# A change to a kernel

A Trainium2 kernel in raw Bass. Each change is traced through the code before it is run; then its result is given, and at the end why.

## The inputs

From the reference program:

~~~python
kernel_name = 'mk_decoder_postln_d1_seqx_r4_299f48'
~~~

The reference program's inputs, by name, type and shape:

~~~text
x: float32 [8, 512, 256]
ctx_1024: float32 [8, 64, 256]
L0_attn_ln_g: float32 [256]
L0_attn_ln_b: float32 [256]
L0_attn_W_in: float32 [1024, 256]
L0_attn_conv_w: float32 [512, 4]
L0_attn_conv_b: float32 [512]
L0_attn_W_x: float32 [48, 512]
L0_attn_W_dt: float32 [512, 16]
L0_attn_dt_bias: float32 [512]
L0_attn_A_log: float32 [512, 16]
L0_attn_D: float32 [512]
L0_attn_W_out: float32 [256, 512]
L0_xattn_Wq: float32 [256, 256]
L0_xattn_Wk: float32 [256, 256]
L0_xattn_Wv: float32 [256, 256]
L0_xattn_gru_wih: float32 [768, 256]
L0_xattn_gru_whh: float32 [768, 256]
L0_xattn_gru_bih: float32 [768]
L0_xattn_gru_bhh: float32 [768]
L0_xattn_slot_norm_w: float32 [256]
L0_xattn_input_norm_w: float32 [256]
L0_ffn_W_fc: float32 [1024, 256]
L0_ffn_W_proj: float32 [256, 1024]
~~~

## The kernel

This version passes the check below. Parts that the changes do not touch are left out, as marked.

~~~python
from contextlib import ExitStack
import concourse.bass as bass
from concourse import mybir
F32 = mybir.dt.float32
BF16 = mybir.dt.bfloat16
ALU = mybir.AluOpType
ACT = mybir.ActivationFunctionType
AX = mybir.AxisListType
P = 128
BATCH, L, E = 8, 512, 256
DIN, NS, DTR, KC = 512, 16, 16, 4
M = 64
F = 4 * E
NI = 3
ET, DT, FT, TT = E // P, DIN // P, F // P, L // P
BC = 2 * NS
PAIRS = NS // 2
GROUPS = DT * PAIRS
LAG = 2
SCALE = float(E) ** -0.5
LN_EPS, RMS_EPS = 1e-5, 1e-6
BETA, THRESHOLD, STEPS = 0.9, 1.0, 5
HR = 3
LN_EXP = "natural_log_exp_and_others"
COLS = {}
_at = 0
for _name, _n in (("conv_w", DT * KC), ("conv_b", DT), ("dt_bias", DT), ("A_log", DT * NS), ("D", DT),
                  ("bih", 6), ("bhh", 6), ("slot_w", ET), ("input_w", ET), ("ln_g", ET), ("ln_b", ET)):
    COLS[_name] = slice(_at, _at + _n)
    _at += _n
NCOLS = _at
COUNTS = """
next_stat next_aggr next_ve next_rs next_norm next_full xnT_ready u_full pre_full upad_zero uacc_ready conv_step uth_ready u_ready
z_full zth_ready sz_ready bc_split dtin_ready sp_abs sp_exp sp_ln dt_ready dtu_ready da_zero yt_ready yback_full
cb_full cb_ready bcb_full da_ready mul_done scan_done hc_done hsum_done ypost_done yz_done
op_half op_full res_done post_stat post_aggr post_ve post_rs post_norm post_full hT_loaded
c_sq c_ve c_rs c_norm x_full pnT_ready g_ready vw_ready sq_ready lnss_done rsb_done sc_done mx_done nmx_done ex_done
rz_done an0_done lnv_done rt_done eps_done newton_done an_done trz_ready nh_ready v1_done v2_done n_ready d_done e_done h_done
xs_done x2_stat x2_aggr x2_ve x2_rs x2_norm x2T_ready
f_full unit_read f_sq fd_full spike x2_kept out_res out_stat out_aggr out_ve out_rs out_norm
xin_load xres_load ctx_load out_store
""".split()
def decoder_layer(nc, x, ctx_in, cols_d, w_inT, w_xT, w_dtT, w_outT, wq_d, wk_d, wv_d, wihT, whhT, w_fcT, w_prT, out):
    with ExitStack() as ctx:
        def sb(name, shape, dt=F32):
            return ctx.enter_context(nc.sbuf_tensor(name, shape, dt))
        def ps(name, shape):
            return ctx.enter_context(nc.psum_tensor(name, shape, F32))
        w_in = sb("w_in", [P, ET, 2 * DIN])
        w_x = sb("w_x", [P, DT, DTR + 3 * BC])
        w_dt = sb("w_dt", [3 * BC + DTR, DIN])[3 * BC:, :]
        w_out = sb("w_out", [P, DT, E])
        whh = sb("whh", [P, ET, 3 * E])
        wvih = sb("wvih", [P, ET, 3 * E])
        mqk = sb("mqk", [P, ET, E])
# ... lines 56 to 83 left out
        sz = sb("sz", [P, DT, L])
        dt = sb("dt", [P, DT, L])
        dtu = sb("dtu", [P, DT, L])
        cb = sb("cb", [P, NS, L])
        bcs = sb("bcs", [3 * BC, L], BF16)
        x1 = sb("x1", [P, TT, E])
        hT = sb("hT", [P, ET, L])
        x2 = sb("x2", [P, TT, E])
        x2_old = sb("x2_old", [P, TT, E])
        x2T = sb("x2T", [P, ET, L])
        xs = sb("xs", [P, 4, 2 * L])
        tr, tz, nh, nn = (xs[:, j, :] for j in range(4))
        y_sb = sb("y_sb", [P, 2 * L])[:]
        reg_m = sb("reg_m", [P, 4 * L])
        mem, acc = reg_m[:, 0:2 * L], reg_m[:, 2 * L:4 * L]
        hid = reg_m[:].rearrange("p (f t) -> p f t", t=L)
        xres = mem.rearrange("p (i e) -> p i e", e=E)
        cnt = sb("cnt", [P, 2 * L], BF16)[:]
        sc = sb("sc", [M, L])
        an = sb("an", [M, L])
        rt = sb("rt", [M, L])
        gT = sb("gT", [P, ET, M])
        pnT = sb("pnT", [P, ET, M])
        vw = sb("vw", [M, 3 * E])
        ctxt = sb("ctxt", [M, E])
        small = sb("small", [M, 8])
        stats = {n: (sb(f"{n}_st", [P, TT, 6]), sb(f"{n}_mv", [P, TT, 2]), sb(f"{n}_var", [P, TT]),
                     sb(f"{n}_rstd", [P, TT])) for n in ("next", "post", "x2", "out")}
        pb = ps("pb", [P, 4, L])
        py = ps("py", [P, L])
        pc = ps("pc", [P, L])
        px = ps("px", [P, 2, L])
        def c_bank(n):
            return py[:] if n in (1, 3) else pc[:]
        def c_reads_before(n):
            return {2: 1, 3: 2, 4: 3}.get(n, n)
        z_banks = (pc[:], py[:], pb[:, 0, :], pb[:, 1, :])
        s = {n: ctx.enter_context(nc.semaphore(n)) for n in COUNTS}
        late_weights_in = ctx.enter_context(nc.semaphore("late_weights_in"))
        weights_in = ctx.enter_context(nc.semaphore("weights_in"))
        consts_done = ctx.enter_context(nc.semaphore("consts_done"))
        params_done = ctx.enter_context(nc.semaphore("params_done"))
        setup_full = ctx.enter_context(nc.semaphore("setup_full"))
        setup_copied = ctx.enter_context(nc.semaphore("setup_copied"))
        a_done = ctx.enter_context(nc.semaphore("a_done"))
        arrived = ctx.enter_context(nc.semaphore("arrived"))
        resumed = ctx.enter_context(nc.semaphore("resumed"))
        go = ctx.enter_context(nc.semaphore("go"))
        def col(name, j):
            return cols[:, COLS[name].start + j:COLS[name].start + j + 1]
        def tokens(dram, b):
            return dram[bass.ds(b, 1)].rearrange("a (i p) e -> (a p) i e", p=P)
        wq, wk, wv = (xs[:, 0:2, :].rearrange("p a (b t) -> p (a b) t", b=2)[:, j, :].rearrange("p (k n) -> p k n", k=ET) for j in range(3))
        wih = xs[:, 2:4, :].rearrange("p a t -> p (a t)")[:, 0:ET * 3 * E].rearrange("p (k n) -> p k n", k=ET)
        def k_rows(w):
            return w.rearrange("(k p) n -> p k n", p=P)
# ... lines 140 to 142 left out
        MERGE_SLOT = 10
        block = ctx.enter_context(nc.Block())
        def meet(eng, nxt):
            eng.drain().then_inc(arrived, 1)
            eng.wait_ge(go, nxt)
            eng.sem_inc(resumed, 1)
        def iterations(eng, body):
            for i in range(3):
                body(i, True, i >= 1, i >= 2, False)
            with eng.Fori(3, BATCH) as i:
                body(i, True, True, True, True)
            for i in range(BATCH, BATCH + 3):
                body(i, False, i == BATCH, i <= BATCH + 1, True)
        SLOTS = GROUPS + LAG + 1
        SPIKE_OPS = 2 + 3 * (STEPS - 1)
        def chunk_end(g):
            c, r = divmod(g - LAG, PAIRS)
            return c - 1 if 1 <= c <= DT and r == 0 else None
        plan = {}
        def place(position, *steps):
            plan.setdefault(position, []).extend(steps)
        def place_round(k, positions):
            parts = ([("sq", k)], [("norm", k)], [("score", k)], [("gate_h", k, 0)], [("soft", k)], [("colsum", k)], [("renorm", k)],
                     [("gate_x", k, 0), ("gate_h", k, 1), ("gate_x", k, 1)], [("gate_h", k, 2), ("gate_x", k, 2)],
                     [("gate_h", k, 3), ("gate_x", k, 3), ("cand_h", k, 0)],
                     [("cand_h", k, 1), ("cand_x", k, 0), ("cand_x", k, 1)], [("cand", k)], [("update", k)])
            for position, part in zip(positions, parts):
                place(position, *part)
        place("start", ("ctx", 0), ("spike", 0), ("ctx_norm",))
        place("z", ("ctx", 1), ("ctx", 2))
        place("u", ("ctx", 3))
        place("x", *(("spike", n) for n in range(1, 3)))
        place("dt", *(("spike", n) for n in range(3, 6)))
        for n in range(6, SPIKE_OPS):
            place(n - 6, ("spike", n))
        UPS = FT // 2
        units = [(half, *unit) for half in range(2) for unit in [("up", f) for f in range(UPS)] + [("down", i2) for i2 in range(TT)]]
        for position, (half, name, j) in zip((10, 11, 12, 13, 18, 19, 19, 20, 21, 22, 23, 24, 29, 30, 31, 32), units):
            place(position, (name, half, j))
        place_round(0, ("u", "x", "dt", "dt", *range(9)))
        place_round(1, (9, 9, 10, 10, *range(11, 20)))
        place_round(2, (20, 20, 21, 21, *range(22, 31)))
        place(1, ("sp_exp",))
        place(2, ("sp_ln",))
        for c in range(1, DT):
            place(2 * c + 1, ("dt", c))
        place(8, ("out_stats",))
        place(9, ("out_norm",))
        place(26, ("keep_x2",))
        place(27, ("next_stats",))
        place(31, ("final", 0))
        place(32, ("final", 1))
        place(33, ("final", 2), ("final", 3))
        SPIKE_STEPS, FFN_STEPS, MAMBA_STEPS = ("spike", "out_stats", "out_norm"), ("up", "down", "keep_x2"), ("next_stats", "sp_exp", "sp_ln", "dt")
        def reads_before(half, name, j):
            return half * (UPS + TT // 2) + (j if name == "up" else UPS + j // 2)
        def reads_before_slot(g):
            return sum(step[0] == "up" or (step[0] == "down" and step[2] % 2 == 1)
                       for position in range(g) for step in plan.get(position, ()))
        def chunks_back(g):
            return sum(chunk_end(position) is not None for position in range(g + 1))
        def take(position, slot_step, mamba, slots, ffn, spikes):
            for step in plan.get(position, ()):
                kind = step[0]
                if (spikes if kind in SPIKE_STEPS else ffn if kind in FFN_STEPS else mamba if kind in MAMBA_STEPS else slots):
                    if kind in ("up", "down"):
                        slot_step(*step, back=chunks_back(position) if mamba else 0, spikes=spikes, mamba=mamba)
                    else:
                        slot_step(*step, spikes=spikes, ffn=ffn)
        @block.sync
        def _(sp_):
            for dst, src in loads:
                sp_.dma_start(dst[:], src).then_inc(weights_in, 16)
            for dst, src in late_loads:
                sp_.dma_start(dst[:], src).then_inc(late_weights_in, 16)
            sp_.wait_ge(weights_in, 16 * len(loads))
            sp_.wait_ge(arrived, 4)
            sp_.sem_clear(range(s[COUNTS[0]].num, s[COUNTS[-1]].num + 1))
            sp_.sem_clear(arrived)
            sp_.sem_inc(go, 1)
            def body(i, mamba, slots, ffn, spikes):
                waits = []
                if mamba:
                    sp_.dma_start(xin[:], tokens(x, (i + 1) % BATCH)).then_inc(s["xin_load"], 16)
                    if slots:
                        sp_.wait_ge(s["pnT_ready"], 2)
                    sp_.dma_start(ctxt[:], ctx_in[bass.ds(i, 1)].rearrange("a m e -> (a m) e")).then_inc(s["ctx_load"], 16)
                    waits += ["xin_load", "ctx_load"]
                if spikes:
                    sp_.wait_ge(s["out_norm"], TT)
                    sp_.dma_start(tokens(out, i - 3), acc.rearrange("p (i e) -> p i e", e=E)).then_inc(s["out_store"], 16)
                    waits += ["out_store"]
                if mamba:
                    if ffn:
                        sp_.wait_ge(s["fd_full"], 2 * TT)
                    sp_.dma_start(xres, tokens(x, i)).then_inc(s["xres_load"], 16)
                    waits += ["xres_load"]
                for w in waits:
                    sp_.wait_ge(s[w], 16)
                sp_.wait_ge(arrived, 4)
                sp_.sem_clear(range(s[COUNTS[0]].num, s[COUNTS[-1]].num + 1))
                sp_.sem_clear(arrived)
                sp_.sem_inc(go, 1)
            iterations(sp_, body)
        @block.gpsimd
        def _(pool):
            pool.memset(ones[:], 1.0).then_inc(consts_done, 1)
            pool.memset(mhalf[:], -0.5).then_inc(consts_done, 1)
            pool.memset(rms_eps[:], RMS_EPS).then_inc(consts_done, 1)
            pool.memset(ident[:], 0.0).then_inc(consts_done, 1)
# ... lines 253 to 255 left out
            def rstd(name):
                pool.wait_ge(s[f"{name}_ve"], 1)
                pool.tensor_tensor(stats[name][3][:], stats[name][2][:], mhalf[:], ALU.pow).then_inc(s[f"{name}_rs"], 1)
            pool.memset(upad[:, :, 0:KC - 1], 0.0).then_inc(s["upad_zero"], 1)
            rstd("next")
            meet(pool, 1)
            def slot_step(step, k=0, j=0, back=0, ffn=False, spikes=False, mamba=False):
                if (step, k) == ("ctx", 0):
                    pool.wait_ge(s["c_ve"], 1)
                    pool.tensor_tensor(small[:, 2:3], small[:, 1:2], mhalf[0:M, 0:1], ALU.pow).then_inc(s["c_rs"], 1)
                elif step == "cand":
                    pool.wait_ge(s["n_ready"], ET * (k + 1))
                    pool.tensor_tensor(nh, hT[:].rearrange("p a t -> p (a t)"), nn, ALU.subtract).then_inc(s["d_done"], 1)
                elif (step, k) == ("final", 1):
                    rstd("x2")
                elif step == "out_stats":
                    rstd("out")
                elif step == "next_stats":
                    rstd("next")
                elif step == "dt":
                    step_size(k)
            def step_size(c):
                pool.wait_ge(s["sp_ln"], c + 1)
                pool.tensor_tensor(dt[:, c], dt[:, c], sp[:, c], ALU.add).then_inc(s["dt_ready"], 1)
                pool.wait_ge(s["dt_ready"], c + 1)
                pool.tensor_tensor(dtu[:, c], dt[:, c], u2[:, c], ALU.mult).then_inc(s["dtu_ready"], 1)
            def body(i, mamba, slots, ffn, spikes):
                def filler(position):
                    take(position, slot_step, mamba, slots, ffn, spikes)
                for position in ("start", "z", "u", "x"):
                    filler(position)
                if mamba:
                    pool.wait_ge(s["conv_step"], (KC - 1) * DT)
                    pool.wait_ge(s["bc_split"], 5)
                    pool.wait_ge(s["pre_full"], DT + 1)
                    pool.memset(d_a[:, :, :, 0:1], 0.0).then_inc(s["da_zero"], 1)
                    step_size(0)
                filler("dt")
                for g in range(SLOTS):
                    if mamba and g < GROUPS:
                        q = g % PAIRS
                        pool.wait_ge(s["scan_done"], g + 1)
                        pool.wait_ge(s["cb_ready"], 2 * q + 2)
                        pool.tensor_tensor(h[:, g % HR], h[:, g % HR], cb[:, 2 * q:2 * q + 2], ALU.mult).then_inc(s["hc_done"], 1)
                    if mamba and chunk_end(g) is not None:
                        c = chunk_end(g)
                        pool.wait_ge(s["ypost_done"], c + 1)
                        pool.tensor_tensor(yv[:, c], yv[:, c], sz[:, c], ALU.mult).then_inc(s["yz_done"], 1)
                    filler(g)
                if mamba:
                    pool.wait_ge(s["scan_done"], GROUPS)
                    pool.memset(upad[:, :, 0:KC - 1], 0.0).then_inc(s["upad_zero"], 1)
                    rstd("post")
                meet(pool, i + 2)
            iterations(pool, body)
        @block.tensor
        def _(pe):
            def merge_weights():
                pe.wait_ge(late_weights_in, 16 * len(late_loads))
                for e1 in range(ET):
                    for d in range(ET):
                        mm = pe.matmul(px[:, e1, 0:E], wk[:, d, e1 * P:(e1 + 1) * P], wq[:, d, :], start=(d == 0), stop=(d == ET - 1))
                mm.then_inc(setup_full, 1)
                for e1 in range(ET):
                    pe.wait_ge(setup_copied, e1 + 1)
                    for j in range(2):
                        for d in range(ET):
                            mm = pe.matmul(px[:, j, 0:384], wv[:, d, e1 * P:(e1 + 1) * P], wih[:, d, j * 384:(j + 1) * 384],
                                           start=(d == 0), stop=(d == ET - 1))
                    mm.then_inc(setup_full, 1)
            def next_transposes():
                pe.wait_ge(s["next_norm"], TT)
                for e in range(ET):
                    for i2 in range(TT):
                        mm = pe.transpose((pc, py)[e][:, i2 * P:(i2 + 1) * P], xn[:, i2, e * P:(e + 1) * P], ident[:])
                    mm.then_inc(s["next_full"], 1)
            def u_proj(c):
                if c == 0:
                    pe.wait_ge(s["xnT_ready"], ET)
                for e in range(ET):
                    mm = pe.matmul(pb[:, c, :], w_in[:, e, c * P:(c + 1) * P], xnT[:, e], start=(e == 0), stop=(e == ET - 1))
                mm.then_inc(s["u_full"], 1)
# ... lines 338 to 342 left out
            meet(pe, 1)
            def slot_step(step, k=0, j=0, back=0, ffn=False, spikes=False, mamba=False):
                if step == "ctx":
                    if k == 1:
# ... lines 347 to 367 left out
                if step == "norm":
                    pe.wait_ge(s["vw_ready"], 2)
                    if k:
                        pe.wait_ge(s["h_done"], k)
                        pe.wait_ge(s["v2_done"], 2 * k)
                    pe.wait_ge(s["sq_ready"], k + 1)
# ... lines 374 to 408 left out
                elif step == "final":
                    if k == 0:
                        pe.wait_ge(s["h_done"], NI)
                        pe.wait_ge(s["v2_done"], 2 * NI)
                        for i2 in range(TT):
                            for e in range(ET):
# ... lines 415 to 423 left out
            def x_proj():
                pe.wait_ge(s["u_ready"], DT)
                for c in range(DT):
                    mm = pe.matmul(pb[0:3 * BC + DTR, 2, :], w_x[:, c], u2[:, c], start=(c == 0), stop=(c == DT - 1))
                mm.then_inc(s["pre_full"], 1)
            def dt_proj():
                pe.wait_ge(s["dtin_ready"], 1)
                for c in range(DT):
                    if c == 2:
                        pe.wait_ge(s["bc_split"], 2)
                    pe.matmul(pb[:, c, :], w_dt[:, c * P:(c + 1) * P], dtin, start=True, stop=True).then_inc(s["pre_full"], 1)
            def z_proj(c):
                for e in range(ET):
                    mm = pe.matmul(z_banks[c], w_in[:, e, (DT + c) * P:(DT + c + 1) * P], xnT[:, e], start=(e == 0), stop=(e == ET - 1))
                mm.then_inc(s["z_full"], 1)
            def out_proj(c):
                for i2 in range(TT):
                    mm = pe.matmul(pb[:, i2, 0:E], yv[:, c, i2 * P:(i2 + 1) * P], w_out[:, c], start=(c == 0), stop=(c == DT - 1))
                    if c == DT - 1:
                        mm.then_inc(s["op_full"], 1)
                if c == 1:
                    mm.then_inc(s["op_half"], 1)
            def unit_start(half, name, j, back):
                if reads_before(half, name, j):
                    pe.wait_ge(s["unit_read"], reads_before(half, name, j))
                if back:
                    pe.wait_ge(s["ypost_done"], back)
            def ffn_up(half, j, back, mamba):
                if mamba and half == 0 and j == 0:
                    pe.wait_ge(s["cb_ready"], NS)
                unit_start(half, "up", j, back)
                f = half * UPS + j
                for e in range(ET):
                    mm = pe.matmul(pc[:], w_fc[:, e, f * P:(f + 1) * P], x2T[:, e], start=(e == 0), stop=(e == ET - 1))
                mm.then_inc(s["f_full"], 1)
            def ffn_down(half, i2, back):
                unit_start(half, "down", i2, back)
                pe.wait_ge(s["f_sq"], UPS * (half + 1))
                for j in range(UPS):
                    mm = pe.matmul(pc[:, (i2 % 2) * E:(i2 % 2 + 1) * E], hid[:, j, i2 * P:(i2 + 1) * P], w_pr[:, half * UPS + j],
                                   start=(j == 0), stop=(j == UPS - 1))
                mm.then_inc(s["fd_full"], 1)
            def bcb(g):
                n = 2 * (g % PAIRS)
                if g < 2:
                    pe.wait_ge(s["sp_abs"], 2 * g + 2)
                    pe.wait_ge(s["bc_split"], 5)
                else:
                    pe.wait_ge(s["scan_done"], g - 1)
                for j in range(2):
                    mm = pe.matmul(pb[:, 2 * (g % 2) + j, :], sel[:, n + j:n + j + 1].to_broadcast([3 * BC, P]), bcs[:], start=True, stop=True)
                mm.then_inc(s["bcb_full"], 1)
            def cbm(n):
                if n < 2:
                    pe.wait_ge(s["sz_ready"], DT)
                else:
                    pe.wait_ge(s["cb_ready"], c_reads_before(n))
                pe.matmul(c_bank(n), sel[:, NS + n:NS + n + 1].to_broadcast([3 * BC, P]), bcs[:], start=True, stop=True).then_inc(s["cb_full"], 1)
            def hsum(g):
                c, q = g // PAIRS, g % PAIRS
                pe.wait_ge(s["hc_done"], g + 1)
                if q == 0 and c:
                    pe.wait_ge(s["yt_ready"], c)
                for j in range(2):
                    for i2 in range(TT):
                        cols_ = slice(i2 * P, (i2 + 1) * P)
                        mm = pe.matmul(py[:, cols_], h[:, g % HR, j, cols_], ident[:], is_transpose=True,
                                       start=(q == 0 and j == 0 and i2 == 0), stop=(q == PAIRS - 1 and j == 1), skip_group_check=True)
                mm.then_inc(s["hsum_done"], 1)
            def y_back(c, reads):
                if reads:
                    pe.wait_ge(s["unit_read"], reads)
                pe.wait_ge(s["yt_ready"], c + 1)
                for i2 in range(TT):
                    mm = pe.transpose(pc[:, i2 * P:(i2 + 1) * P], yv[:, c, i2 * P:(i2 + 1) * P], ident[:])
                mm.then_inc(s["yback_full"], 1)
            def body(i, mamba, slots, ffn, spikes):
                def filler(position):
                    take(position, slot_step, mamba, slots, ffn, spikes)
                filler("start")
                if mamba:
                    for c in range(DT):
                        z_proj(c)
                filler("z")
                filler("u")
                if mamba:
                    x_proj()
                filler("x")
                if mamba:
                    pe.wait_ge(s["sz_ready"], DT)
                    dt_proj()
                filler("dt")
                for g in range(SLOTS):
                    if mamba:
                        if g == 0:
                            bcb(0)
                        if g + 1 < GROUPS:
                            bcb(g + 1)
                        if g == 0:
                            cbm(0)
                            cbm(1)
                        if g + 1 < PAIRS:
                            cbm(2 * g + 2)
                        if chunk_end(g) is not None:
                            y_back(chunk_end(g), reads_before_slot(g) if ffn else 0)
                        if LAG <= g < GROUPS + LAG:
                            hsum(g - LAG)
                        if g + 1 < PAIRS:
                            cbm(2 * g + 3)
                        if g == MERGE_SLOT and not slots:
                            merge_weights()
                    filler(g)
                if mamba:
                    pe.wait_ge(s["scan_done"], GROUPS)
                    pe.wait_ge(s["yz_done"], DT - 1)
                    for c in range(DT - 1):
                        out_proj(c)
                    pe.wait_ge(s["yz_done"], DT)
                    out_proj(DT - 1)
                if mamba:
                    next_transposes()
                    pe.wait_ge(s["res_done"], TT)
                    u_proj(0)
                    u_proj(1)
                    pe.wait_ge(s["post_norm"], TT)
                    if slots:
                        pe.wait_ge(s["x2T_ready"], ET)
                    for e in range(ET):
                        for i2 in range(TT):
                            mm = pe.transpose(px[:, e, i2 * P:(i2 + 1) * P], x1[:, i2, e * P:(e + 1) * P], ident[:])
                        mm.then_inc(s["post_full"], 1)
                    u_proj(2)
                    u_proj(3)
                meet(pe, i + 2)
            iterations(pe, body)
        @block.scalar
        def _(act):
            def merge_weights():
                act.wait_ge(setup_full, 1)
                act.activation(mqk[:], px[:, :, 0:E], ACT.Copy).then_inc(setup_copied, 1)
                for e1 in range(ET):
                    act.wait_ge(setup_full, 2 + e1)
                    act.activation(wvih[:, e1, :].rearrange("p (j n) -> p j n", n=384), px[:, :, 0:384], ACT.Copy).then_inc(setup_copied, 1)
            act.wait_ge(weights_in, 16 * len(loads))
            act.activation(neg_a[:], cols[:, COLS["A_log"]], ACT.Exp).then_inc(a_done, 1)
            def next_copies():
                for e in range(ET):
                    act.wait_ge(s["next_full"], e + 1)
                    act.activation(xnT[:, e], (pc, py)[e][:], ACT.Identity, scale=col("ln_g", e), bias=col("ln_b", e)).then_inc(s["xnT_ready"], 1)
            def u_copies(j):
                act.wait_ge(s["u_full"], j + 1)
                act.activation(upad[:, j, KC - 1:], pb[:, j, :], ACT.Copy)
                act.activation(u2[:, j], pb[:, j, :], ACT.Identity, scale=col("conv_w", j * KC + KC - 1),
                               bias=col("conv_b", j)).then_inc(s["uacc_ready"], 1)
# ... lines 578 to 581 left out
            meet(act, 1)
            def slot_step(step, k=0, j=0, back=0, ffn=False, spikes=False, mamba=False):
                if step == "ctx":
                    if k == 0:
                        act.activation(sc[:, 0:E], ctxt[:], ACT.Square, accum_out=small[:, 0:1]).then_inc(s["c_sq"], 1)
# ... lines 587 to 600 left out
                if step == "sq":
                    if k:
                        act.wait_ge(s["h_done"], k)
                    act.activation(nn, hT[:].rearrange("p a t -> p (a t)"), ACT.Square).then_inc(s["sq_ready"], 1)
                elif step == "norm":
# ... lines 606 to 627 left out
                elif step == "up":
                    if spikes and k == 0 and j == 0:
                        act.wait_ge(s["out_norm"], TT)
                    if spikes and k == 0 and j == 2:
                        act.wait_ge(s["out_store"], 16)
                    act.wait_ge(s["f_full"], UPS * k + j + 1)
                    act.activation(hid[:, j], pc[:], ACT.Relu).then_inc(s["unit_read"], 1)
                    act.wait_ge(s["unit_read"], reads_before(k, "up", j) + 1)
                    act.activation(hid[:, j], hid[:, j], ACT.Square).then_inc(s["f_sq"], 1)
                elif step == "down" and k == 0 and j % 2:
                    act.wait_ge(s["fd_full"], j + 1)
                    act.activation(y_sb[:, (j // 2) * L:(j // 2 + 1) * L], pc[:], ACT.Copy).then_inc(s["unit_read"], 1)
                elif step == "keep_x2":
                    if spikes:
                        act.wait_ge(s["out_res"], 1)
                    act.activation(x2_old[:], x2[:], ACT.Copy).then_inc(s["x2_kept"], 1)
                elif step == "sp_exp":
                    act.activation(sp[:, 1:], sp[:, 1:], ACT.Exp, scale=-1.0).then_inc(s["sp_exp"], 1)
                elif step == "sp_ln":
                    act.wait_ge(s["sp_exp"], 2)
                    for c in range(1, DT):
                        act.activation(sp[:, c], sp[:, c], ACT.Ln, bias=1.0).then_inc(s["sp_ln"], 1)
                elif step == "cand":
                    for j in range(ET):
# ... lines 652 to 654 left out
                elif step == "final" and k == 3:
                    for e in range(ET):
                        act.wait_ge(s["x_full"], 4 + 10 * NI + 2 + e)
                        act.activation(x2T[:, e], px[:, e, :], ACT.Copy).then_inc(s["x2T_ready"], 1)
            def body(i, mamba, slots, ffn, spikes):
                def filler(position):
                    take(position, slot_step, mamba, slots, ffn, spikes)
                filler("start")
                def u_tanh(j):
                    act.wait_ge(s["conv_step"], 6 * (j // 2) + 5 + j % 2)
                    act.activation(dtu[:, j], u2[:, j], ACT.Tanh, scale=0.5).then_inc(s["uth_ready"], 1)
                def z_tanh(j):
                    act.wait_ge(s["z_full"], j + 1)
                    act.activation(sz[:, j], z_banks[j], ACT.Tanh, scale=0.5).then_inc(s["zth_ready"], 1)
                def softplus_parts(c):
                    act.wait_ge(s["pre_full"], 2 + c)
                    act.activation(dt[:, c], pb[:, c, :], ACT.Relu, bias=col("dt_bias", c))
                    act.activation(sp[:, c], pb[:, c, :], ACT.Abs, bias=col("dt_bias", c)).then_inc(s["sp_abs"], 1)
# ... lines 673 to 686 left out
                if mamba:
                    act.wait_ge(s["pre_full"], 1)
                    act.activation(dtin, pb[3 * BC:3 * BC + DTR, 2, :], ACT.Copy).then_inc(s["dtin_ready"], 1)
                filler("x")
                if mamba:
                    softplus_parts(0)
                    act.wait_ge(s["sp_abs"], 1)
                    act.activation(sp[:, 0], sp[:, 0], ACT.Exp, scale=-1.0).then_inc(s["sp_exp"], 1)
                    act.wait_ge(s["sp_exp"], 1)
                    act.activation(sp[:, 0], sp[:, 0], ACT.Ln, bias=1.0).then_inc(s["sp_ln"], 1)
                    for c in range(1, DT):
                        softplus_parts(c)
                filler("dt")
                def cb_copy(n):
                    act.wait_ge(s["cb_full"], n + 1)
                    act.activation(cb[:, n], c_bank(n), ACT.Copy).then_inc(s["cb_ready"], 1)
                def decay(g):
                    c, n = g // PAIRS, 2 * (g % PAIRS)
                    if g == 0:
                        act.wait_ge(s["da_zero"], 1)
                    if g % PAIRS == 0:
                        act.wait_ge(s["dt_ready"], c + 1)
                    if g >= 2:
                        act.wait_ge(s["scan_done"], g - 1)
                    for j in range(2):
                        ins = act.activation(d_a[:, g % 2, j, 1:], dt[:, c, 1:], ACT.Exp, scale=neg_a[:, c * NS + n + j:c * NS + n + j + 1])
                    ins.then_inc(s["da_ready"], 1)
                for g in range(SLOTS):
                    if mamba:
# ... lines 716 to 718 left out
                            cb_copy(1)
                        if g + 1 < PAIRS:
                            cb_copy(2 * g + 2)
                        if g + 1 < GROUPS:
                            decay(g + 1)
                        if g + 1 < PAIRS:
                            cb_copy(2 * g + 3)
                        if g > LAG and (g - LAG) % PAIRS == PAIRS - 1:
                            c = (g - LAG) // PAIRS
                            act.wait_ge(s["hsum_done"], PAIRS * (c + 1))
                            act.wait_ge(s["dt_ready"], DT)
                            act.activation(yv[:, c], py[:], ACT.Copy).then_inc(s["yt_ready"], 1)
                        if g == MERGE_SLOT and not slots:
                            merge_weights()
                    filler(g)
                if mamba:
                    next_copies()
                    act.wait_ge(s["upad_zero"], 1)
                    u_copies(0)
                    u_copies(1)
                    if slots:
                        act.wait_ge(s["x_full"], 4 + 10 * NI + 1)
                    for e in range(ET):
                        act.wait_ge(s["post_full"], e + 1)
                        act.activation(hT[:, e], px[:, e, :], ACT.Copy).then_inc(s["hT_loaded"], 1)
                    u_copies(2)
                    u_copies(3)
                meet(act, i + 2)
            iterations(act, body)
        @block.vector
        def _(dve):
            dve.wait_ge(weights_in, 16 * len(loads))
            dve.wait_ge(a_done, 1)
            dve.wait_ge(consts_done, 5)
            dve.tensor_scalar(neg_a[:], neg_a[:], -1.0, None, ALU.mult)
            dve.tensor_tensor(half_b[:], cols[:, COLS["bih"]], cols[:, COLS["bhh"]], ALU.add).then_inc(params_done, 1)
            dve.wait_ge(params_done, 1)
            dve.tensor_copy(half_b[:, 4:6], cols[:, COLS["bhh"].start + 4:COLS["bhh"].start + 6]).then_inc(params_done, 1)
            dve.wait_ge(params_done, 2)
            dve.tensor_scalar(half_b[:], half_b[:], 0.5, None, ALU.mult)
            dve.tensor_scalar(half_d[:], cols[:, COLS["D"]], 0.5, None, ALU.mult)
            dve.tensor_scalar(g_scale[:], cols[:, COLS["slot_w"]], SCALE, None, ALU.mult)
            dve.tensor_scalar(w_x[:, :, 3 * BC:], w_x[:, :, 3 * BC:], 0.5, None, ALU.mult)
            for r in range(3):
                o = r * BC
                dve.tensor_scalar(w_x[:, :, o:o + NS], w_x[:, :, o:o + NS], 0.25, None, ALU.mult)
                dve.tensor_scalar(w_x[:, :, o + NS:o + BC], w_x[:, :, o + NS:o + BC], 0.5, None, ALU.mult)
            dve.tensor_tensor(sel32[:], ident[0:3 * BC, 0:BC], ident[0:3 * BC, BC:2 * BC], ALU.add).then_inc(params_done, 1)
            dve.wait_ge(params_done, 3)
# ... lines 768 to 770 left out
            def norm_stats(name, src):
                st, mv, var, _ = stats[name]
                for i2 in range(TT):
                    dve.bn_stats(st[:, i2], src[:, i2]).then_inc(s[f"{name}_stat"], 1)
                dve.wait_ge(s[f"{name}_stat"], TT)
                for i2 in range(TT):
                    dve.bn_aggr(mv[:, i2], st[:, i2]).then_inc(s[f"{name}_aggr"], 1)
                dve.wait_ge(s[f"{name}_aggr"], TT)
                dve.tensor_scalar(var[:], mv[:, :, 1], LN_EPS, None, ALU.add).then_inc(s[f"{name}_ve"], 1)
            def norm_apply(name, src, dst):
                _, mv, _, rstd = stats[name]
                dve.wait_ge(s[f"{name}_rs"], 1)
                for i2 in range(TT):
                    dve.tensor_scalar(dst[:, i2], src[:, i2], mv[:, i2, 0:1], rstd[:, i2:i2 + 1], ALU.subtract,
                                      ALU.mult).then_inc(s[f"{name}_norm"], 1)
            norm_stats("next", xin)
            norm_apply("next", xin, xn)
            meet(dve, 1)
            def slot_step(step, k=0, j=0, back=0, ffn=False, spikes=False, mamba=False):
                if step == "spike":
                    spike(k)
                elif step == "out_stats":
                    dve.wait_ge(s["out_res"], 1)
                    norm_stats("out", memv)
                elif step == "out_norm":
                    norm_apply("out", memv, accv)
                elif step == "ctx_norm":
                    dve.wait_ge(s["c_rs"], 1)
                    dve.tensor_scalar(ctxt[:], ctxt[:], small[:, 2:3], None, ALU.mult).then_inc(s["c_norm"], 1)
                elif step == "down" and k == 1 and j % 2:
                    half = y_sb[:, (j // 2) * L:(j // 2 + 1) * L]
                    dve.wait_ge(s["unit_read"], reads_before(k, step, j))
                    dve.wait_ge(s["fd_full"], TT + j + 1)
                    dve.tensor_tensor(half, half, pc[:], ALU.add).then_inc(s["unit_read"], 1)
                elif step == "next_stats":
                    dve.wait_ge(s["xin_load"], 16)
                    norm_stats("next", xin)
                if step == "ctx":
                    if k == 0:
                        dve.wait_ge(s["c_sq"], 1)
# ... lines 811 to 813 left out
                if step == "score":
# ... lines 815 to 818 left out
                    dve.wait_ge(s["mx_done"], k + 1)
                    dve.tensor_scalar(small[:, 4:5], small[:, 3:4], -1.0, None, ALU.mult).then_inc(s["nmx_done"], 1)
                elif step == "soft":
                    dve.wait_ge(s["ex_done"], k + 1)
                    dve.reciprocal(small[:, 6:7], small[:, 5:6]).then_inc(s["rz_done"], 1)
                    dve.wait_ge(s["rz_done"], k + 1)
                    dve.tensor_scalar(an[:], sc[:], small[:, 6:7], None, ALU.mult).then_inc(s["an0_done"], 1)
                elif step == "renorm":
                    dve.wait_ge(s["rt_done"], k + 1)
# ... lines 828 to 832 left out
                elif step == "cand":
                    dve.wait_ge(s["nh_ready"], ET * (k + 1))
                    dve.scalar_tensor_tensor(nh, tr, 1.0, nh, ALU.add, ALU.mult).then_inc(s["v1_done"], 1)
                    dve.wait_ge(s["v1_done"], k + 1)
                    for j2 in range(ET):
# ... lines 838 to 840 left out
                elif step == "update":
                    dve.wait_ge(s["d_done"], k + 1)
                    dve.scalar_tensor_tensor(nh, tz, 1.0, nh, ALU.add, ALU.mult).then_inc(s["e_done"], 1)
                    dve.wait_ge(s["e_done"], k + 1)
                    dve.scalar_tensor_tensor(hT[:].rearrange("p a t -> p (a t)"), nh, 0.5, nn, ALU.mult, ALU.add).then_inc(s["h_done"], 1)
                elif step == "final":
                    x2v = x2[:].rearrange("p i e -> p (i e)")
                    if k == 0:
                        if ffn:
                            dve.wait_ge(s["x2_kept"], 1)
                        dve.wait_ge(s["x_full"], 4 + 10 * NI + 1)
                        dve.tensor_tensor(x2v, px[:].rearrange("p a t -> p (a t)"), x1[:].rearrange("p i e -> p (i e)"),
                                          ALU.add).then_inc(s["xs_done"], 1)
                        dve.wait_ge(s["xs_done"], 1)
                        norm_stats("x2", x2)
                    if k == 1:
                        norm_apply("x2", x2, x2)
            def spike(n):
                if n == 0:
                    dve.tensor_scalar(cnt, y_sb, THRESHOLD, None, ALU.is_gt).then_inc(s["spike"], 1)
                    return
                dve.wait_ge(s["spike"], n)
                if n == SPIKE_OPS - 1:
                    dve.scalar_tensor_tensor(mem, cnt, 1.0 / STEPS, x2_old[:].rearrange("p i e -> p (i e)"), ALU.mult,
                                             ALU.add).then_inc(s["out_res"], 1)
                    return
                t, k = divmod(n - 1, 3)
                old = mem if t else y_sb
                if k == 0:
                    ins = dve.scalar_tensor_tensor(acc, old, BETA, y_sb, ALU.mult, ALU.add)
                if k == 1:
                    ins = dve.scalar_tensor_tensor(mem, old, THRESHOLD, acc, ALU.is_gt, ALU.subtract, reverse1=True)
                if k == 2:
                    ins = dve.scalar_tensor_tensor(cnt, mem, THRESHOLD, cnt, ALU.is_gt, ALU.add)
                ins.then_inc(s["spike"], 1)
            memv = mem.rearrange("p (i e) -> p i e", e=E)
            accv = acc.rearrange("p (i e) -> p i e", e=E)
            def body(i, mamba, slots, ffn, spikes):
                def filler(position):
                    take(position, slot_step, mamba, slots, ffn, spikes)
                def gate(c):
                    dve.wait_ge(s["zth_ready"], c + 1)
                    dve.scalar_tensor_tensor(sz[:, c], sz[:, c], 1.0, z_banks[c], ALU.add, ALU.mult).then_inc(s["sz_ready"], 1)
                filler("start")
                if mamba:
                    for c0 in (0, 2):
                        for t in range(KC - 1):
                            for c in (c0, c0 + 1):
                                if t:
                                    dve.wait_ge(s["conv_step"], 3 * c0 + 2 * t + c - c0 - 1)
                                dve.scalar_tensor_tensor(u2[:, c], upad[:, c, t:t + L], col("conv_w", c * KC + t), u2[:, c],
                                                         ALU.mult, ALU.add).then_inc(s["conv_step"], 1)
                filler("z")
                if mamba:
                    for c in range(DT):
                        dve.wait_ge(s["uth_ready"], c + 1)
                        dve.scalar_tensor_tensor(u2[:, c], dtu[:, c], 1.0, u2[:, c], ALU.add, ALU.mult).then_inc(s["u_ready"], 1)
                    for c in range(DT):
                        gate(c)
                filler("x")
                if mamba:
                    dve.wait_ge(s["pre_full"], 1)
# ... lines 903 to 909 left out
                    dve.tensor_tensor(bcs[2 * BC:3 * BC], bcr[2 * BC:3 * BC], bcs[2 * BC:3 * BC], ALU.subtract).then_inc(s["bc_split"], 1)
                filler("dt")
                def mul(g):
                    c, b = g // PAIRS, 2 * (g % 2)
                    dve.wait_ge(s["bcb_full"], g + 1)
                    if g % PAIRS == 0:
                        dve.wait_ge(s["dtu_ready"], c + 1)
                    dve.tensor_tensor(pb[:, b:b + 2, :], pb[:, b:b + 2, :], dtu[:, c:c + 1, :].to_broadcast([P, 2, L]),
                                      ALU.mult).then_inc(s["mul_done"], 1)
                def scan(g):
                    b = 2 * (g % 2)
                    dve.wait_ge(s["da_ready"], g + 1)
                    dve.wait_ge(s["mul_done"], g + 1)
                    if g >= HR:
                        dve.wait_ge(s["hsum_done"], g - HR + 1)
                    dve.tensor_tensor_scan(h2[:, g % HR], d_a2[:, g % 2], pb[:, b:b + 2, :].rearrange("p a t -> p (a t)"), 0.0,
                                           ALU.mult, ALU.add).then_inc(s["scan_done"], 1)
                for g in range(SLOTS):
                    if mamba:
                        if g == 0:
                            mul(0)
                        if g < GROUPS:
                            scan(g)
                        if g + 1 < GROUPS:
                            mul(g + 1)
                        if chunk_end(g) is not None:
                            c = chunk_end(g)
                            dve.wait_ge(s["yback_full"], c + 1)
                            dve.scalar_tensor_tensor(yv[:, c], u2[:, c], half_d[:, c:c + 1], pc[:], ALU.mult, ALU.add).then_inc(s["ypost_done"], 1)
                        if g == MERGE_SLOT and not slots:
                            dve.wait_ge(late_weights_in, 16 * len(late_loads))
                            dve.tensor_scalar(w_out[:], w_out[:], 0.5, None, ALU.mult)
                    filler(g)
                if mamba:
                    dve.wait_ge(s["op_half"], 1)
                    norm_apply("next", xin, xn)
                    dve.wait_ge(s["xres_load"], 16)
                    for i2 in range(TT):
                        dve.wait_ge(s["op_full"], i2 + 1)
                        dve.scalar_tensor_tensor(xres[:, i2], xres[:, i2], 2.0, pb[:, i2, 0:E], ALU.mult, ALU.add).then_inc(s["res_done"], 1)
                    dve.wait_ge(s["res_done"], TT)
                    norm_stats("post", xres)
                    norm_apply("post", xres, x1)
                meet(dve, i + 2)
            iterations(dve, body)
def kernel(**inputs):
    import numpy as np
    import concourse.bacc as bacc
    from concourse.bass_utils import run_bass_kernel_spmd
    def rows(a, n):
        a = np.asarray(a).reshape(n, P, -1)
        return a.transpose(1, 0, 2).reshape(P, -1)
    w = {k: np.asarray(v) for k, v in inputs.items()}
    w_x = w["L0_attn_W_x"].T
    cols = np.concatenate([rows(w["L0_attn_conv_w"], DT), rows(w["L0_attn_conv_b"], DT), rows(w["L0_attn_dt_bias"], DT),
                           rows(w["L0_attn_A_log"], DT), rows(w["L0_attn_D"], DT), rows(w["L0_xattn_gru_bih"], 6),
                           rows(w["L0_xattn_gru_bhh"], 6), rows(w["L0_xattn_slot_norm_w"], ET),
                           rows(w["L0_xattn_input_norm_w"], ET), rows(w["L0_attn_ln_g"], ET), rows(w["L0_attn_ln_b"], ET)], axis=1)
# ... lines 968 to 978 left out
    args = [nc.dram_tensor(k, a.shape, F32, kind="ExternalInput").ap() for k, a in arrays.items()]
    out = nc.dram_tensor("x_out", (BATCH, L, E), F32, kind="ExternalOutput").ap()
# ... lines 981 to 984 left out
~~~

## The check

Each version is built for the chip and then run in the instruction-level simulator with its race detector on. The run must end, and the outputs must be finite and agree with the reference within bounds. A version can fail by a data race, a semaphore race, a deadlock, NaN or inf, wrong values, a read of memory that it has not written, or a refusal by the build. The simulator fills memory that was never written with NaN and refuses most reads of bytes that still belong to an earlier tile. The race detector takes semaphore waits and drains, with what follows from them, as order. Queue order serves between TensorE's matmuls and transposes, except in the row-tile case below; on another engine it does not order a compute instruction's write after an earlier compute instruction's read, whatever the distance. It also counts as data races, when nothing orders them, two engines on one PSUM bank and 32-partition quadrant, reads included; two matmuls from different row tiles of one tiling mode into one bank and quadrant; and two Pool instructions in which different Q7 cores both read or both write the same 16 partitions, the cores being counted from each operand's start partition. A wait on an engine's compute instruction covers its earlier compute instructions. Most reads of SBUF or PSUM bytes last written under another tensor's name are refused, padding included.

## Change 1, to the kernel above

~~~diff
--- before.py
+++ after.py
@@ -37,7 +37,7 @@
 c_sq c_ve c_rs c_norm x_full pnT_ready g_ready vw_ready sq_ready lnss_done rsb_done sc_done mx_done nmx_done ex_done
 rz_done an0_done lnv_done rt_done eps_done newton_done an_done trz_ready nh_ready v1_done v2_done n_ready d_done e_done h_done
 xs_done x2_stat x2_aggr x2_ve x2_rs x2_norm x2T_ready
-f_full unit_read f_sq fd_full spike x2_kept out_res out_stat out_aggr out_ve out_rs out_norm
+f_full unit_read f_sq fd_full early_spike spike x2_kept out_res out_stat out_aggr out_ve out_rs out_norm
 xin_load xres_load ctx_load out_store
 """.split()
 def decoder_layer(nc, x, ctx_in, cols_d, w_inT, w_xT, w_dtT, w_outT, wq_d, wk_d, wv_d, wihT, whhT, w_fcT, w_prT, out):
@@ -97,7 +97,7 @@
         reg_m = sb("reg_m", [P, 4 * L])
         mem, acc = reg_m[:, 0:2 * L], reg_m[:, 2 * L:4 * L]
         hid = reg_m[:].rearrange("p (f t) -> p f t", t=L)
-        xres = mem.rearrange("p (i e) -> p i e", e=E)
+        xres = tr.rearrange("p (i e) -> p i e", e=E)
         cnt = sb("cnt", [P, 2 * L], BF16)[:]
         sc = sb("sc", [M, L])
         an = sb("an", [M, L])
@@ -158,6 +158,7 @@
         def chunk_end(g):
             c, r = divmod(g - LAG, PAIRS)
             return c - 1 if 1 <= c <= DT and r == 0 else None
+        EARLY_SPIKES = 6
         plan = {}
         def place(position, *steps):
             plan.setdefault(position, []).extend(steps)
@@ -168,13 +169,11 @@
                      [("cand_h", k, 1), ("cand_x", k, 0), ("cand_x", k, 1)], [("cand", k)], [("update", k)])
             for position, part in zip(positions, parts):
                 place(position, *part)
-        place("start", ("ctx", 0), ("spike", 0), ("ctx_norm",))
+        place("start", ("ctx", 0), ("ctx_norm",))
         place("z", ("ctx", 1), ("ctx", 2))
         place("u", ("ctx", 3))
-        place("x", *(("spike", n) for n in range(1, 3)))
-        place("dt", *(("spike", n) for n in range(3, 6)))
-        for n in range(6, SPIKE_OPS):
-            place(n - 6, ("spike", n))
+        for position, n in zip((33, 33, "end", "end", "end", "post", "x", "x", "dt", "dt", "dt", 0, 1, 2), range(SPIKE_OPS)):
+            place(position, ("early_spike" if n < EARLY_SPIKES else "spike", n))
         UPS = FT // 2
         units = [(half, *unit) for half in range(2) for unit in [("up", f) for f in range(UPS)] + [("down", i2) for i2 in range(TT)]]
         for position, (half, name, j) in zip((10, 11, 12, 13, 18, 19, 19, 20, 21, 22, 23, 24, 29, 30, 31, 32), units):
@@ -186,14 +185,14 @@
         place(2, ("sp_ln",))
         for c in range(1, DT):
             place(2 * c + 1, ("dt", c))
-        place(8, ("out_stats",))
-        place(9, ("out_norm",))
+        place(4, ("out_stats",))
+        place(5, ("out_norm",))
         place(26, ("keep_x2",))
         place(27, ("next_stats",))
         place(31, ("final", 0))
         place(32, ("final", 1))
-        place(33, ("final", 2), ("final", 3))
-        SPIKE_STEPS, FFN_STEPS, MAMBA_STEPS = ("spike", "out_stats", "out_norm"), ("up", "down", "keep_x2"), ("next_stats", "sp_exp", "sp_ln", "dt")
+        place("end", ("final", 2), ("final", 3))
+        SPIKE_STEPS, FFN_STEPS, MAMBA_STEPS = ("spike", "out_stats", "out_norm"), ("up", "down", "keep_x2", "early_spike"), ("next_stats", "sp_exp", "sp_ln", "dt")
         def reads_before(half, name, j):
             return half * (UPS + TT // 2) + (j if name == "up" else UPS + j // 2)
         def reads_before_slot(g):
@@ -233,8 +232,10 @@
                     sp_.dma_start(tokens(out, i - 3), acc.rearrange("p (i e) -> p i e", e=E)).then_inc(s["out_store"], 16)
                     waits += ["out_store"]
                 if mamba:
-                    if ffn:
-                        sp_.wait_ge(s["fd_full"], 2 * TT)
+                    if slots:
+                        sp_.wait_ge(s["h_done"], NI)
+                    else:
+                        sp_.wait_ge(s["scan_done"], GROUPS)
                     sp_.dma_start(xres, tokens(x, i)).then_inc(s["xres_load"], 16)
                     waits += ["xres_load"]
                 for w in waits:
@@ -538,6 +539,8 @@
                     pe.wait_ge(s["yz_done"], DT - 1)
                     for c in range(DT - 1):
                         out_proj(c)
+                filler("end")
+                if mamba:
                     pe.wait_ge(s["yz_done"], DT)
                     out_proj(DT - 1)
                 if mamba:
@@ -731,6 +734,7 @@
                         if g == MERGE_SLOT and not slots:
                             merge_weights()
                     filler(g)
+                filler("end")
                 if mamba:
                     next_copies()
                     act.wait_ge(s["upad_zero"], 1)
@@ -787,7 +791,7 @@
             norm_apply("next", xin, xn)
             meet(dve, 1)
             def slot_step(step, k=0, j=0, back=0, ffn=False, spikes=False, mamba=False):
-                if step == "spike":
+                if step in ("spike", "early_spike"):
                     spike(k)
                 elif step == "out_stats":
                     dve.wait_ge(s["out_res"], 1)
@@ -856,10 +860,13 @@
                     if k == 1:
                         norm_apply("x2", x2, x2)
             def spike(n):
+                done = s["early_spike"] if n < EARLY_SPIKES else s["spike"]
                 if n == 0:
-                    dve.tensor_scalar(cnt, y_sb, THRESHOLD, None, ALU.is_gt).then_inc(s["spike"], 1)
+                    dve.wait_ge(s["unit_read"], 2 * (UPS + TT // 2))
+                    dve.tensor_scalar(cnt, y_sb, THRESHOLD, None, ALU.is_gt).then_inc(done, 1)
                     return
-                dve.wait_ge(s["spike"], n)
+                if n != EARLY_SPIKES:
+                    dve.wait_ge(done, n if n < EARLY_SPIKES else n - EARLY_SPIKES)
                 if n == SPIKE_OPS - 1:
                     dve.scalar_tensor_tensor(mem, cnt, 1.0 / STEPS, x2_old[:].rearrange("p i e -> p (i e)"), ALU.mult,
                                              ALU.add).then_inc(s["out_res"], 1)
@@ -872,7 +879,7 @@
                     ins = dve.scalar_tensor_tensor(mem, old, THRESHOLD, acc, ALU.is_gt, ALU.subtract, reverse1=True)
                 if k == 2:
                     ins = dve.scalar_tensor_tensor(cnt, mem, THRESHOLD, cnt, ALU.is_gt, ALU.add)
-                ins.then_inc(s["spike"], 1)
+                ins.then_inc(done, 1)
             memv = mem.rearrange("p (i e) -> p i e", e=E)
             accv = acc.rearrange("p (i e) -> p i e", e=E)
             def body(i, mamba, slots, ffn, spikes):
@@ -940,6 +947,7 @@
                             dve.wait_ge(late_weights_in, 16 * len(late_loads))
                             dve.tensor_scalar(w_out[:], w_out[:], 0.5, None, ALU.mult)
                     filler(g)
+                filler("end")
                 if mamba:
                     dve.wait_ge(s["op_half"], 1)
                     norm_apply("next", xin, xn)
@@ -949,6 +957,8 @@
                         dve.scalar_tensor_tensor(xres[:, i2], xres[:, i2], 2.0, pb[:, i2, 0:E], ALU.mult, ALU.add).then_inc(s["res_done"], 1)
                     dve.wait_ge(s["res_done"], TT)
                     norm_stats("post", xres)
+                filler("post")
+                if mamba:
                     norm_apply("post", xres, x1)
                 meet(dve, i + 2)
             iterations(dve, body)
~~~

### Trace

1. The diff in order.
   - `early_spike` joins COUNTS.
   - `xres` moves from `mem` to `tr` (`xs[:, 0, :]`).
   - `EARLY_SPIKES = 6`. The 14 spike steps are re-placed: 0,1 at 33; 2,3,4 at "end"; 5 at "post"; 6,7 at "x"; 8,9,10 at "dt"; 11,12,13 at slots 0,1,2.
   - `out_stats`/`out_norm` move to slots 4/5, and `final` 2,3 to "end". `early_spike` becomes an FFN step.
   - Sync gates the `xres` DMA on `h_done` 3, or on `scan_done` 32 when `slots` is false.
   - PE gets `filler("end")` before `out_proj(3)`; ACT and DVE get it after the slots. DVE gets `filler("post")` between the post stats and norm.
   - `spike(n)` picks its semaphore and waits.

2. Semaphores. `sem_clear` covers the range from the first to the last name of COUNTS, and `early_spike` is inside. It is cleared after four drained arrivals. One more semaphore leaves the total below the 256 on the core, of which some are reserved. No SBUF is added.

3. Shape of `xres`. `tr` holds 2L = 1024 fp32, and `(i e)` with e=256 gives i=4=TT, as before. Both the DMA and the DVE operands stay in SBUF.

4. Does the DMA overwrite `tr` while round 2 still uses it? Round 2's positions are 20,20,21,21,22..30, so `update` is at 30. The visible reader of `tr` is the `cand` op `scalar_tensor_tensor(nh, tr, ...)`, which increments `v1_done`. `update` increments `h_done` later on the same DVE queue, after waits on `d_done` and `e_done`. A wait on `h_done` 3 covers the earlier DVE read, and ACT's write of `tr` precedes that read. The gate lines are left out, but their results feed `cand` and `update`. Closed on the printed lines.

5. Iteration 0 has no rounds, but `wq` and `wk` lie in `tr` (blocks 0 and 1 of 512 floats each). PE reads them in `merge_weights` at slot 10, after `late_weights_in`. `scan(31)` waits `mul_done` 32; `mul(31)` waits `bcb_full` 32; PE issues `bcb(31)` at slot 30, behind the merge matmuls. `scan_done` 32 therefore covers those reads and, through PE's wait, the weight DMAs. `wv` lies in `tz`, untouched.

6. Who touches `tr` after the load? DVE waits `xres_load` 16, adds in place with `res_done`, takes stats after `res_done` 4, and then runs `norm_apply("post", xres, x1)`. ACT next writes `tr` in the following iteration, after DVE's drain and `go`. The order holds.

7. Spike 0 at slot 33 reads `y_sb`. Reads per iteration: half 0 gives 4 ups + 2 downs, half 1 the same, so 12 = `2 * (UPS + TT // 2)`. The last two are DVE's own adds into `y_sb`. The wait is reachable and covers the last write. The earlier read of `cnt`, by spike 13 at slot 2, is covered because `out_stats` waits `out_res` 1.

8. Spike 1 writes `acc` (hid 2,3) and spike 2 writes `mem` (hid 0,1). PE's last reads of `hid` are `down` half 1, i2=3 at slot 32; DVE waited `fd_full` TT+3+1 = 8 there. ACT's squares precede these through `f_sq`. The output DMA of `acc` finished before ACT's `up` j=2, through `out_store` 16. So both regions are free.

9. Wait values. n=1..5 wait `early_spike` 1..5. n=6 has no wait, but DVE's drain and the meeting lie between n=5 and n=6. n=7..13 wait `spike` 1..7, and n=6..12 give seven increments. n=5 reads and writes `mem`, n=6 reads `mem`; neither `xres` nor any printed line touches `reg_m` between "post" and "x". The values `mem`, `acc`, `cnt` survive. The divmod arithmetic for t and k is unchanged.

10. Which iterations? Early steps run when `ffn`, late ones when `spikes`. `ffn` first holds at i=2 and `spikes` at 3; `ffn` last at BATCH+1 and `spikes` at BATCH+2. In the loop both hold. DVE's "end" and "post" fillers are outside `if mamba`, so the tail runs them too.

11. `y_sb` and `x2_old`. The last reader of `y_sb` is n=10 at "dt"; ACT rewrites it at slot 19, after its wait on `out_norm` 4 at slot 10. `x2_old` is read by n=13, and `keep_x2` at 26 waits `out_res`. Both close.

12. Can `out_stats` at 4 and `out_norm` at 5 deadlock? DVE has `out_res` from slot 2. Pool's `rstd("out")` in slot 4 follows its `hc` for g=4, which needs `scan_done` 5, issued by DVE before its slot-4 filler. DVE then runs `scan(5)`, needing `hsum_done` 3, fed by Pool's g=2. Its `norm_apply` gets `out_rs`. No cycle. Sync's output DMA waits `out_norm` 4, and `acc`'s last spike reader was waited on.

13. `final` 2/3 at "end". The PE lines of `final` 2 are left out; their result is consumed as `x_full` 4+30+2+e. DVE runs `final` 1 at slot 32 with Pool's `rstd` at 32, before any "end". PE reaches "end" after `scan_done` 32 and `yz_done` 3, the latter from Pool at slot 26. ACT's copy of `yv[:, 3]` happens at slot 33, before its "end", so `y_back(3)` at slot 34 is fed. ACT's wait in `final` 3 is then met by PE. Post transposes into `px` still wait `x2T_ready` 2, and `x2T`'s last PE reads were the ups at 24. Pool and sync have nothing in `final` 2/3. For i=BATCH the fillers stand outside `if mamba`, so they run.

14. Correcting a possible gap in step 13: PE's `out_proj(0..2)` now goes before the `px` transposes, but it writes `pb` and DVE's `op_half` still comes at c=1. `next_transposes` into `pc`/`py` still follows `yz_done` 4, hence DVE's read of `pc`; `hsum`'s `py` was copied before `yt_ready` 4. No bank is shared at once.

15. `take` calls `chunks_back(position)` only for up/down, all at integer positions. `reads_before_slot` also uses integers, and string keys do no harm there. The printed `slot_step` branches ignore `early_spike` except DVE's.

16. Weighing. No failing schedule appears. The riskiest new access is the `xres` DMA onto `tr`, closed by `sp_.wait_ge(s["h_done"], NI)` and, in iteration 0, by `scan_done` 32. The residual doubt lies in left-out users of `xs`. The forecast is a pass.

Verdict before the run: it passes the check (chance of passing: 89 in 100).

### Result

The version passed the check.

## Why change 1 passed

A near version failed with a data race:

~~~text
RaceCondition: Single-core race (core 0)
READ(reg_m) without proper synchronization with prior op WRITE(reg_m) which is DVE instruction #698, but this READ is only synchronized with DVE instructions through #692.
Prior Instruction I-6785 : DVE TensorScalarPtr wait:S[spike]>=1 out=[dt.float32@reg_m_set+1024:[[2048, 128], [1, 1024]]] in=[dt.float32@y_sb_set:[[1024, 128], [1, 1024]], 0.9, dt.float32@y_sb_set:[[1024, 128], [1, 1024]]] op0=AluOpType.mult reverse0=False op1=AluOpType.add reverse1=False apply_transpose=False is_tensor_scalar_addr=False is_scalar_tensor_tensor=True is_tensor_tensor_scan=False negate_second_output=False  update:S[spike]++1
[cut]
~~~

From that version to this one:

~~~diff
--- before.py
+++ after.py
@@ -38,5 +38,5 @@
 rz_done an0_done lnv_done rt_done eps_done newton_done an_done trz_ready nh_ready v1_done v2_done n_ready d_done e_done h_done
 xs_done x2_stat x2_aggr x2_ve x2_rs x2_norm x2T_ready
-f_full unit_read f_sq fd_full spike x2_kept out_res out_stat out_aggr out_ve out_rs out_norm
+f_full unit_read f_sq fd_full early_spike spike x2_kept out_res out_stat out_aggr out_ve out_rs out_norm
 xin_load xres_load ctx_load out_store
 """.split()
@@ -861,10 +861,11 @@
                         norm_apply("x2", x2, x2)
             def spike(n):
+                done = s["early_spike"] if n < EARLY_SPIKES else s["spike"]
                 if n == 0:
                     dve.wait_ge(s["unit_read"], 2 * (UPS + TT // 2))
-                    dve.tensor_scalar(cnt, y_sb, THRESHOLD, None, ALU.is_gt).then_inc(s["spike"], 1)
+                    dve.tensor_scalar(cnt, y_sb, THRESHOLD, None, ALU.is_gt).then_inc(done, 1)
                     return
                 if n != EARLY_SPIKES:
-                    dve.wait_ge(s["spike"], n if n < EARLY_SPIKES else n - EARLY_SPIKES)
+                    dve.wait_ge(done, n if n < EARLY_SPIKES else n - EARLY_SPIKES)
                 if n == SPIKE_OPS - 1:
                     dve.scalar_tensor_tensor(mem, cnt, 1.0 / STEPS, x2_old[:].rearrange("p i e -> p (i e)"), ALU.mult,
@@ -879,5 +880,5 @@
                 if k == 2:
                     ins = dve.scalar_tensor_tensor(cnt, mem, THRESHOLD, cnt, ALU.is_gt, ALU.add)
-                ins.then_inc(s["spike"], 1)
+                ins.then_inc(done, 1)
             memv = mem.rearrange("p (i e) -> p i e", e=E)
             accv = acc.rearrange("p (i e) -> p i e", e=E)
~~~

The tightest spot is the spike chain, which now runs across two iterations. Inside one iteration with `ffn` and `spikes` both true, the late steps n=6..13 come first and the early steps n=0..5 come at slot 33, "end" and "post". The late steps n=6..12 give seven increments.

In the near version both groups counted on `s["spike"]`, which is cleared only at the meeting. The count therefore already stood at 7 when n=1..5 waited for 1..5, so those waits ordered nothing. The message fits: its prior write is `wait:S[spike]>=1`, reads `y_sb` twice and writes `reg_m` at +1024, which is spike 1 writing `acc`. The reader is not named; likely it is spike 2, whose wait for 2 was already met.

`done = s["early_spike"] if n < EARLY_SPIKES else s["spike"]` gives each group a counter that starts at zero, so on `early_spike` value n can come only from steps 0..n-1. From n=5 to n=6 the order comes from `eng.drain().then_inc(arrived, 1)` and `go`.

The rule is the check's: waits and drains count as order. The Vector page adds that DVE's DRAIN does not make a same-engine read-after-write safe. The near version on a chip: not run.

The trace in hindsight. The forecast was right. Step 9 decided it: `early_spike` 1..5, seven increments on `spike`, and the drain between n=5 and n=6. It did not say that one shared counter would already hold 7 when the early waits came, which is what the near version's failure shows. Steps 4, 6 and 13 leaned on left-out lines (the gates that use `tr`, and PE's part of `final`). The pass settles, for the simulator, the doubt in step 16 about the `xres` load onto `tr`, and the doubt in step 12 about a deadlock.

To carry over. When part of a counted chain moves behind its own later part in the same clearing period, recount the semaphore's value as each wait is reached: an absolute threshold already passed by the other part's increments orders nothing among the moved steps, even on one Vector queue.
